# Transformer layer: rotary attention with relative bias, then routed column feed-forward

A Trainium2 kernel in raw Bass, and a series of changes to it. Each change is traced through the code, then its result is given.

The kernel processes 8 batches of 1024 tokens in 256-token chunks, four to a batch: normalization, query/key/value projections with rotation, attention by groups of four heads, and a feed-forward stage weighted by a per-token choice. Every engine walks one shared list, `order.stages`, and runs its own part of each stage in list order, with chunks of different stages overlapped. Tiles such as `stats`, `moments`, `y2` and `moments2` exist once and are rewritten for every chunk, while `x` and `turns` have two slots. Nothing is ordered automatically: each producer raises a counting semaphore and consumers and later writers wait for counts, in the stages below mostly derived from the chunk index, `n` for the front stages and `m` for the feed-forward stages.

## The inputs

The reference program's inputs, by name, type and shape:

~~~text
L0_attn_x: float32 [8, 1024, 256]
L0_attn_Wq: float32 [256, 256]
L0_attn_bq: float32 [256]
L0_attn_Wk: float32 [256, 256]
L0_attn_bk: float32 [256]
L0_attn_Wv: float32 [256, 256]
L0_attn_bv: float32 [256]
L0_attn_Wp: float32 [256, 256]
L0_attn_bp: float32 [256]
L0_attn_rel_bias_table: float32 [32, 16]
L0_ffn_col_emb: float32 [16, 256]
L0_ffn_gate_w1: float32 [256, 128]
L0_ffn_gate_b1: float32 [128]
L0_ffn_gate_w2: float32 [128, 16]
L0_ffn_gate_b2: float32 [16]
L0_ffn_W_cols: float32 [16, 256, 64]
L0_ffn_b_cols: float32 [16, 64]
L0_ffn_proj_w: float32 [1024, 256]
L0_ffn_proj_b: float32 [256]
L0_ffn_ln_g: float32 [256]
L0_ffn_ln_b: float32 [256]
~~~

## The kernel

This version passes the check below. Parts that the changes do not touch are left out, as marked.

~~~python
from contextlib import ExitStack
import numpy as np
import concourse.bass as bass
from concourse import mybir
from concourse.alu_op_type import AluOpType as ALU
F32 = mybir.dt.float32
BF16 = mybir.dt.bfloat16
ACT = mybir.ActivationFunctionType
AX = mybir.AxisListType
P = 128
B, T, C = 8, 1024, 256
H, D = 16, 16
GH = 4
NG = H // GH
NT = T // P
CT = 2
CH = CT * P
NC = T // CH
KC = C // P
E = 16
N = 64
EM = E * N // P
BUCKETS = 32
LOWEST = -3.0e38
OFF = -1.0e30
STACK = 6 * D
Q_PARTS = (0, 0, 0, 1, 1, 2)
K_PARTS = (0, 1, 2, 0, 1, 0)
LEAD = NG + 1
HALF = 512
EXTRA = E
QKV = 3 * C + EXTRA
STEPS = [
# ... lines 34 to 37 left out
NS = len(STEPS)
SLOTS = NS * GH
BIASED = [0, 1, 2, 6, 7, 8, 9]
LAST_STEP = (2, NS - 1)
RING = 3
PROBS = 4
SETUP = 4
ROW_TILES = [
# ... lines 46 to 53 left out
EARLY, LATE = range(3), range(3, len(ROW_TILES))
ALL_ROWS = [(h, k) for ks in (EARLY, LATE) for h in range(GH) for k in ks]
FIRST_LATE = (0, LATE[0])
MIDDLE, LAST = (3, 5, 6), (4, 7, 8, 9)
FIRST_ROWS = [(h, k) for ks in (EARLY, MIDDLE, LAST) for h in range(GH) for k in ks]
FIRST_MIDDLE, FIRST_LAST = (0, MIDDLE[0]), (0, LAST[0])
SHEARED = 32
PV_AFTER = 8
SPREAD = 4
SHEAR = 3 * P
N_OFF = 512
CHOSEN_STEPS = 8
NORM_STEPS = 5
M_PIECE = 2
C_PIECES = CT * EM // M_PIECE
N_PIECES = 2
BESIDE = {1: [('columns', 3)],
# ... lines 71 to 78 left out
          10: [('skip', None), ('rest_in', None)],
          11: [('qk_begun', 0), ('qk', 0)],
          12: [('load_q', None), ('v', 0)],
          15: [('qk_begun', 1)],
          16: [('qk', 1)],
          17: [('hidden', None)],
          19: [('v', 1)],
          21: [('gate', None), ('o_turn', 0)],
          23: [('cast', 0)],
          25: [('left', 0), ('middle', 0)],
          26: [('y_turn', 0)],
          28: [('load_k', None), ('project_begun', 0)],
          29: [('project', 0)],
          30: [('cast', 1)],
          31: [('left', 1)],
          32: [('y_turn', 1)],
          34: [('middle', 1)],
          35: [('project_begun', 1)],
          37: [('project', 1)]}
OPENING = [("columns", 0), ("columns", 1), ("columns", 2)]
NEURONS = [("neurons", (k, m)) for k in range(EM // N_PIECES) for m in range(N_PIECES)]
FIRST = ["stats", "center", "x_turn", "qk_begun 0", "qk 0", "qk_begun 1", "qk 1", "turn 1", "v 0", "v 1",
         "hidden", "gate"]
BETWEEN = ["next center", "cast 0", "left 0", "choose", "cast 1", "left 1", "next x_turn", "middle 0", "later stats", "tie",
           "middle 1", "next qk_begun 0", "next qk 0", "choice", "next qk_begun 1", "next qk 1", "next v 0",
           "next turn 1", "next v 1", "next hidden", "mask_turn", "next gate"]
CLOSING = [("load", None), ("load_v", None), ("neurons", (0, 0)), ("neurons", (0, 1)), ("pv", NS - 1), ("o_out", 1),
           ("neurons", (1, 0)), ("neurons", (1, 1)), ("neurons", (2, 0)), ("shift", None),
           ("stats", None), ("choose", None), ("neurons", (2, 1)), ("neurons", (3, 0)), ("finish", None),
           ("neurons", (3, 1)), ("tie", None), ("o_turn", 1), ("shift_turn", None), ("center", None)]
FRONT = {"x_turn", "qk_begun", "qk", "v", "hidden", "gate", "choose", "tie", "cast", "left", "middle"}
FRONT_AHEAD = {"stats", "center"}
FRONT_BEHIND = {"choice", "mask_turn"}
FFN = {"ffn_in", "skip", "neurons"}
FFN_LATER = {"columns", "y2_stats", "finish", "rest_in"}
BANKED = {"x_turn", "qk", "v", "gate", "mask_turn", "o_turn", "shift_turn",
          "columns", "y_turn", "project"}
PE_TIME = {"score": 2, "pv": 9, "columns": 9, "neurons": 10, "x_turn": 4, "qk": 9, "v": 9, "qk_begun": 9,
           "project_begun": 9, "hidden": 9, "mask_turn": 2, "o_turn": 4, "y_turn": 4,
           "project": 9}
DVE_TIME = {"score": 2, "center": 7, "qk": 7, "v": 5, "gate": 1, "choose": 3, "tie": 4, "choice": 3,
            "y2_stats": 10, "mask_turn": 3, "left": 6, "o_turn": 6, "project": 6, "finish": 7, "stats": 10}
def with_rows(plan, first, last, rows):
    spare, most = [], 0
    for at, (stage, arg) in enumerate(plan):
        if first <= at < last:
            dve = 8 if (stage, arg) == ("columns", C_PIECES - 1) else DVE_TIME.get(stage, 0)
            most += PE_TIME.get(stage, 0) - dve + (SPREAD if stage == "score" else 0)
        spare.append(most)
    whole, placed, out = max(spare[first:last]), 0, []
    for at, p in enumerate(plan):
        if at == first:
            out += [("row", row) for row in rows[:2]]
            placed = 2
        if at == last:
            out += [("row", row) for row in rows[placed:]]
            placed = len(rows)
        out.append(p)
        while first <= at < last and placed < len(rows) * spare[at] // whole:
            out.append(("row", rows[placed]))
            placed += 1
    return out
NEEDS = {"qk_begun": "x_turn", "qk": "x_turn", "v": "x_turn", "hidden": "x_turn",
         "project_begun": "y_turn", "project": "y_turn",
         "y_turn": "o_turn", "y2_stats": "columns"}
class Order:
    def __init__(self):
        self.stages, self.banks, self.rings, self.used = [], 0, 0, {}
    def add(self, stage, g, arg=None):
        needs = self.used.get(NEEDS.get(stage))
        if stage == "turn":
# ... lines 150 to 181 left out
        def here(stage):
            return (has_front if stage in FRONT
                    else batch + (g + LEAD + 1) // NC < B if stage in FRONT_AHEAD
                    else batch + (g + LEAD - 1) // NC < B if stage in FRONT_BEHIND else has_ffn if stage in FFN else has_later if stage in FFN_LATER
                    else has_next if stage in ("widen", "shift", "shift_turn")
                    else has_load if stage in ("load_q", "load_k", "load", "load_v")
                    else (g == NG - 1 or (g == 0 and batch > 0)) if stage in ("y_turn", "project_begun", "project")
                    else True)
# ... lines 190 to 202 left out
    def add(stage, g):
        stage, *arg = stage.removeprefix("next ").removeprefix("later ").split()
        o.add(stage, g, int(arg[0]) if arg else None)
    def between(g, beside):
        for stage in BETWEEN:
            at = g + {"next": 1, "later": 2}.get(stage.split()[0], 0)
            if at < 0:
                add(stage, at)
            for stage, at, arg in beside.get(stage, []):
                o.add(stage, at, arg)
    def spread(stages, rows):
        done = 0
        for at, (stage, g, arg) in enumerate(stages):
            o.add(stage, g, arg)
            upto = len(rows) * (at + 1) // len(stages)
            for row in rows[done:upto]:
                o.add("row", -1, row)
            done = upto
    def each(g, text):
        return [(stage, g, int(arg[0]) if arg else None) for stage, *arg in map(str.split, text.split(", "))]
# ... lines 223 to 242 left out
def layer_kernel(nc, a, out):
    ctx = ExitStack()
    with ctx:
        def sb(name, shape, dt=F32):
            return ctx.enter_context(nc.sbuf_tensor(name, shape, dt))
        def pb(name, shape, dt=F32):
            return ctx.enter_context(nc.psum_tensor(name, shape, dt))
        def sem(name):
            return ctx.enter_context(nc.semaphore(name))
        kept_d = nc.dram_tensor("kept_d", (B, NC, P, 2, CT * C), F32, kind="Internal").ap()
        parts_d = nc.dram_tensor("parts_d", (B, 3, 2 * KC, P, T), BF16, kind="Internal").ap()
        v_d = nc.dram_tensor("v_d", (B, P, NT, C), F32, kind="Internal").ap()
        rest_d = nc.dram_tensor("rest_d", (B, P, NT, C), F32, kind="Internal").ap()
        offsets_d = nc.dram_tensor("offsets_d", (2, H, N_OFF), F32, kind="Internal").ap()
        turns_d = nc.dram_tensor("turns_d", (NC, P, 2, CH), F32, kind="Internal").ap()
        sheared_d = nc.dram_tensor("sheared_d", (2, H, SHEARED, SHEAR), F32, kind="Internal").ap()
# ... lines 259 to 290 left out
        ffn_t = again[:, 1, :].rearrange("p (k n) -> p k n", n=CH)
        def normed(g):
            return (skip, ffn_t) if g == -LEAD else (xn, xn_t)
        rest = sb("rest", [P, CT, C])
# ... lines 295 to 415 left out
        def run(engine, body):
            banks, rings = 0, 0
            for order, b in parts_of_run:
                body(order.stages, b, (banks // 2 + SETUP, banks % 2), (rings, rings % RING))
                banks += order.banks
                rings += order.rings
        def bank_use(bank_n, use):
            return (use + bank_n[1]) % 2, bank_n[0] + (use + bank_n[1]) // 2
        def projected(b, g):
            return b if g == NG - 1 else b - 1
        def chunk_of(b, g):
            n = g + LEAD
            if isinstance(b, int) and b < 0:
                return n // NC, n % NC, n
            fb, c = b + n // NC, n % NC
            return fb, c, fb * NC + c
        def ffn_of(b, g, ahead):
            m = g + ahead
            if isinstance(b, int) and b < 0:
                return m // NC, m % NC, m
            fb, c = b + m // NC, m % NC
            return fb, c, fb * NC + c
        def next_group(b, g):
            ab, ag = (0, 0) if g < 0 else (b, g + 1) if g + 1 < NG else (b + 1, 0)
            return ab, ag, ab * NG + ag
        def loaded_group(b, g):
            tb, tg = (0, g + 2) if g < 0 else (b, g + 2) if g + 2 < NG else (b + 1, g + 2 - NG)
            return tb, tg, tb * NG + tg
        def wait(eng, s, value):
            if not isinstance(value, int) or value > 0:
                eng.wait_ge(s, value)
        def alone(eng):
            eng.sem_inc(counted, 1)
        def ropes(n, r):
            return n if n < NC else NC + 2 * (n - NC) + r
        def rotated(eng, n, r):
            if r == 1 and n < NC:
                eng.wait_ge(turn_step, n * 3 + 3)
            else:
                eng.wait_ge(rot_ready, ropes(n, r) + 1)
        def by_sin(n, r):
            return [(rot[:, r, s, :], qk[:, r, 1 - s, :], turns[:, n % 2, 1, :], ALU.mult) for s in range(KC)]
        def by_cos(n, r):
            cos = turns[:, n % 2, 0, :].rearrange("p (o t) -> p o t", o=1).to_broadcast((P, KC, CH))
            return qk[:, r], qk[:, r], cos, ALU.mult
        def added(r):
            return [(rot[:, r, s, :], qk[:, r, s, :], rot[:, r, s, :], op) for s, op in enumerate((ALU.subtract, ALU.add))]
        def sort_weights(eng, r):
            for k in range(KC):
                eng.tensor_copy(w_qkv[:, k, r * C:(r + 1) * C].rearrange("p (s e h) -> p s e h", s=2, h=H),
                                w_raw[:, r, k, :].rearrange("p (h s e) -> p s e h", s=2, h=H)).then_inc(sorted_ready[r], 1)
        block = ctx.enter_context(nc.Block())
        @block.sync
        def _(sp):
            def every(ap1d, n):
                return bass.AP(ap1d.tensor, 0, [[0, P], [1, n]])
            x_v = a["x"].rearrange("b (c t p) f -> b c p t f", c=NC, p=P)
            out_v = out.rearrange("b (c t p) f -> b c p t f", c=NC, p=P)
            def load_x(fb, c):
                wait(sp, xn_ready, fb * NC + c - 1)
                alone(sp)
                sp.dma_start(x[:, c % 2], x_v[fb, c]).then_inc(x_in[c % 2], 16)
# ... lines 478 to 509 left out
            def load_turns(n):
                sp.dma_start(turns[:, n % 2], turns_d[n % NC]).then_inc(turns_in[n % 2], 16)
# ... lines 512 to 524 left out
            def load_late(first, last):
                with nc.allow_non_contiguous_dma(reason="one bias per partition, once"):
                    for dst, src in late_weights[first:last]:
                        sp.dma_start(dst, src).then_inc(columns_in, 16)
            def load_near(r, near, first, last, landed):
                for p in range(0, P, SHEARED):
                    sp.dma_start(near[p:p + SHEARED, first:last, :],
                                 bass.AP(sheared_d.tensor, (r * H + first) * SHEARED * SHEAR + P - r - p,
                                         [[SHEAR - 1, SHEARED], [SHEARED * SHEAR, last - first], [1, 2 * P]])) \
                        .then_inc(landed, 16)
            def part_of(tb, i, at, tg, times):
                return bass.AP(parts_d.tensor, (((tb * 3 + i) * 2 * KC + at) * P + tg * GH) * T + times.start,
                               [[H * T, D], [T, GH], [1, times.stop - times.start]])
            def load_half(tb, tg, part, of, at, stack, landed):
                times = slice(part * HALF, (part + 1) * HALF)
                for r in range(2 * 3):
                    src = part_of(tb, of[r], at, tg, times)
                    sp.dma_start(stack[tg % 2][r * D:(r + 1) * D, :, times], src).then_inc(landed[tg % 2], 16)
            def body(stages, b, bank_n, ring_n):
                for stage, g, arg, banks, rings, needs in stages:
# ... lines 545 to 588 left out
                    elif stage == "load_v":
                        tb, tg, ti = loaded_group(b, g)
                        sp.wait_ge(v_out, (tb + 1) * (NC * 16))
                        alone(sp)
                        wait(sp, v_aug_ready, ti)
                        alone(sp)
                        sp.dma_start(v_in[:, :, :], v_d[tb, :, :, tg * GH * D:(tg + 1) * GH * D]) \
# ... lines 596 to 600 left out
                    elif stage == "x_turn":
                        if g > -LEAD:
                            sp.wait_ge(bank_drained[i], use + 2)
                            alone(sp)
                            sp.dma_start(kept_d[fb, c], kept[:, :, :]).then_inc(kept_out, 16)
                        if not isinstance(n, int) or n + 2 < B * NC:
                            load_x(*((fb, c + 2) if c + 2 < NC else (fb + 1, c + 2 - NC)))
# ... lines 608 to 620 left out
                    elif stage == "ffn_in":
                        mb, mc, m = ffn_of(b, g, 2)
                        sp.wait_ge(kept_out, m * 16)
                        alone(sp)
                        wait(sp, moments2_ready, m)
                        alone(sp)
                        sp.dma_start(again[:, :, :], kept_d[mb, mc]).then_inc(kept_in, 16)
                    elif stage == "rest_in":
                        mb, mc, m = ffn_of(b, g, 1)
                        wait(sp, rest_out, m * 16)
                        alone(sp)
                        sp.dma_start(rest[:, :, :], x_v[mb, mc]).then_inc(x_again, 16)
                    elif stage == "keep_rest":
                        mb, mc, m = ffn_of(b, g, 0)
                        sp.wait_ge(rest_all, m + 1)
                        alone(sp)
                        sp.dma_start(rest_d[mb, :, mc * CT:(mc + 1) * CT, :], rest[:, :, :]).then_inc(rest_out, 16)
                    elif stage == "shift_turn":
                        sp.wait_ge(bank_drained[i], use + 2)
# ... lines 640 to 666 left out
            sp.wait_ge(rest_out, B * NC * 16)
            sp.wait_ge(kept_out, (B * NC - 1) * 16)
        @block.gpsimd
        def _(pool):
# ... lines 671 to 673 left out
            for k, (dst, value) in enumerate(fills):
                wait(pool, filled, k)
                pool.memset(dst, value).then_inc(filled, 1)
            pool.wait_ge(filled, FILLS)
# ... lines 678 to 680 left out
            pool.wait_ge(embedded, 1)
            pool.tensor_scalar(norm[0:E, 1, 0:1], norm[0:E, 0, 0:1], 1e-24, None, ALU.max).then_inc(embedded, 1)
            pool.wait_ge(embedded, 2)
            pool.tensor_tensor(norm[0:E, 2, 0:1], norm[0:E, 1, 0:1], power[0:E, 0:1], ALU.pow) \
                .then_inc(embedded, 1)
            pool.wait_ge(embedded, 4)
            def body(stages, b, bank_n, ring_n):
                for stage, g, arg, banks, rings, needs in stages:
                    fb, c, n = chunk_of(b, g)
                    i, use = bank_use(bank_n, banks)
                    bank = bank_pair[i]
                    tile_n = ring_n[0] + rings
                    ab, ag, gi = next_group(b, g)
                    if stage == "stats":
                        wait(pool, rstd_ready, n)
                        pool.wait_ge(moments_ready, n + 1)
                        alone(pool)
                        pool.tensor_scalar(norm[:, 0, :], moments[:, :, 1], 1e-5, None, ALU.add) \
                            .then_inc(norm_step, 1)
                        pool.wait_ge(norm_step, n * NORM_STEPS + 1)
                        pool.tensor_tensor(rstd[:, :], norm[:, 0, :], power[:, :], ALU.pow) \
                            .then_inc(rstd_ready, 1)
                    elif stage == "finish":
                        mb, mc, m = ffn_of(b, g, 1)
                        pool.wait_ge(y2n_ready, m + 1)
                        for t in range(CT):
                            ins = pool.tensor_tensor(y2n[:, t, :], y2n[:, t, :], gain[:, :], ALU.mult)
                        ins.then_inc(scaled, 1)
                        pool.wait_ge(scaled, m + 1)
                        pool.wait_ge(rest_ready, m + 1)
                        pool.tensor_tensor(rest[:, :, :], rest[:, :, :], y2n[:, :, :], ALU.add) \
                            .then_inc(rest_all, 1)
                    elif stage == "x_turn":
                        pool.wait_ge(rstd_ready, n + 1)
                        pool.wait_ge(norm_step, n * NORM_STEPS + 1)
                        pool.tensor_tensor(norm[:, 1, :], rstd[:, :], rstd[:, :], ALU.mult).then_inc(norm_step, 1)
                        pool.wait_ge(norm_step, n * NORM_STEPS + 2)
                        pool.tensor_tensor(norm[:, 2, :], norm[:, 1, :], moments[:, :, 1], ALU.mult) \
                            .then_inc(norm_step, 1)
                        pool.wait_ge(norm_step, n * NORM_STEPS + 3)
                        alone(pool)
                        pool.tensor_scalar(norm[:, 3, :], norm[:, 2, :], float(C), 1e-24, ALU.mult, ALU.max) \
                            .then_inc(norm_step, 1)
                        pool.wait_ge(norm_step, n * NORM_STEPS + 4)
                        alone(pool)
                        wait(pool, chosen, n * CHOSEN_STEPS - (CHOSEN_STEPS - 1))
                        pool.tensor_tensor(norm[:, 4, :], norm[:, 3, :], power[:, :], ALU.pow) \
                            .then_inc(norm_step, 1)
                    elif stage == "skip":
                        mb, mc, m = ffn_of(b, g, 2)
                        if g == -2:
                            pool.wait_ge(weights_in, LOADS * 16)
                            pool.tensor_tensor(b_rest[:, :], b_rest[:, :], result[:, 0, 0, :], ALU.add) \
                                .then_inc(rest_bias, 1)
                            pool.wait_ge(rest_bias, 1)
                            pool.wait_ge(xn_ready, 1)
                        wait(pool, kept_in, m * 16)
                        for t in range(CT):
                            ins = pool.tensor_tensor(skip[:, t, :], skip[:, t, :], b_proj[:, :], ALU.add)
                        ins.then_inc(skip_ready, 1)
                    elif stage == "qk":
# ... lines 742 to 745 left out
                        pool.wait_ge(turns_in[n % 2], (n // 2 + 1) * 16)
                        wait(pool, left_ready, n * KC + (arg + 1 - KC))
                        for operands in by_sin(n, arg):
                            ins = pool.tensor_tensor(*operands)
# ... lines 750 to 762 left out
                    elif stage == "middle":
                        t = arg
                        pool.wait_ge(mid_ready, n * CT + (t + 1))
                        wait(pool, parts_out[2], n * 16)
                        pool.tensor_tensor(parts[2][:, KC * t:KC * t + KC, :], qk[:, t],
                                           parts[1][:, KC * t:KC * t + KC, :], ALU.subtract).then_inc(lo_ready, 1)
                    elif stage == "widen":
                        if g == -1:
                            pool.wait_ge(padded, PADS)
                        pool.wait_ge(v_in_done, gi * 16 + 16)
                        wait(pool, probs_used, (gi - 1) * NS + PROBS)
                        alone(pool)
                        pool.tensor_copy(v_aug[ag % 2][:, :, :, 0:D],
                                         v_in[:, :, :].rearrange("p t (h d) -> p t h d", d=D)) \
                            .then_inc(v_aug_ready, 1)
                    elif stage == "y2_stats":
                        mb, mc, m = ffn_of(b, g, 1)
                        wait(pool, rstd2_ready, m)
                        pool.wait_ge(moments2_ready, m + 1)
                        alone(pool)
                        pool.tensor_scalar(norm[:, 5, :], moments2[:, :, 1], 1e-5, None, ALU.add) \
                            .then_inc(norm2_step, 1)
                        pool.wait_ge(norm2_step, m + 1)
                        pool.tensor_tensor(rstd2[:, :], norm[:, 5, :], power[:, :], ALU.pow) \
                            .then_inc(rstd2_ready, 1)
            run(pool, body)
        @block.scalar
        def _(act):
# ... lines 791 to 793 left out
            act.sem_inc(o_out, 1)
            act.dma_start(qk[0:BUCKETS + 1, :, :], a["offset_picks"]).then_inc(setup_in, 16)
            act.dma_start(y2[0:BUCKETS, 0, 0:H], a["rel_bias_table"]).then_inc(setup_in, 16)
            act.dma_start(act_t[0:E, 0, :], a["col_emb"]).then_inc(setup_in, 16)
            act.dma_start(ident[:, :], a["ident"]).then_inc(setup_in, 16)
# ... lines 799 to 819 left out
            def body(stages, b, bank_n, ring_n):
                for stage, g, arg, banks, rings, needs in stages:
# ... lines 822 to 844 left out
                    elif stage == "x_turn":
                        act.wait_ge(bank_filled[i], use + 1)
                        wait(act, kept_out, (n - 1) * 16)
                        for t in range(CT):
                            ins = act.activation(normed(g)[1][:, :, t * P:(t + 1) * P],
# ... lines 850 to 865 left out
                    elif stage == "cast":
                        rotated(act, n, arg)
                        wait(act, parts_out[0], n * 16)
                        act.activation(parts[0][:, KC * arg:KC * arg + KC, :], rot[:, arg], ACT.Copy).then_inc(hi_ready, 1)
                    elif stage == "middle":
                        t = arg
                        act.wait_ge(left_ready, n * KC + (t + 1))
                        wait(act, parts_out[1], n * 16)
                        act.activation(parts[1][:, KC * t:KC * t + KC, :], qk[:, t], ACT.Copy).then_inc(mid_ready, 1)
                    elif stage == "mask_turn":
                        act.wait_ge(bank_filled[i], use + 1)
                        act.activation(others_t[:, c, :], bank[0:E, 0:CH], ACT.Copy).then_inc(bank_drained[i], 1)
                    elif stage == "shift_turn":
                        act.wait_ge(bank_filled[i], use + 1)
                        wait(act, shift_in, gi * 48)
                        act.activation(shift_t[:, :], bank[:, :].bitcast(BF16)[0:3 * GH * NT, 0:P], ACT.Copy) \
                            .then_inc(bank_drained[i], 1)
# ... lines 883 to 900 left out
        def _(pe):
# ... lines 902 to 925 left out
            def body(stages, b, bank_n, ring_n):
                for stage, g, arg, banks, rings, needs in stages:
# ... lines 928 to 932 left out
                    G = b * NG + g
# ... lines 934 to 985 left out
                    elif stage == "x_turn":
                        pe.wait_ge(xn_ready, n + 1)
                        for t in range(CT):
                            for k in range(KC):
# ... lines 990 to 1032 left out
                    elif stage == "neurons":
# ... lines 1034 to 1037 left out
                        if arg == (0, 0):
                            wait(pe, kept_in, m_at * 16)
                        if m == 0:
                            pe.wait_ge(ring_drained, tile_n + 1)
# ... lines 1042 to 1079 left out
        def _(dve):
# ... lines 1081 to 1096 left out
            dve.wait_ge(embedded, 3)
            dve.tensor_scalar(y2n[0:E, 1, :], emb, norm[0:E, 2, 0:1], None, ALU.mult).then_inc(embedded, 1)
            dve.wait_ge(filled, FILLS)
            dve.wait_ge(bank_filled[0], SETUP)
            dve.wait_ge(bank_filled[1], 1)
            def each(col):
                return col.rearrange("p (t o) -> p t o", o=1).to_broadcast((P, CT, E))
            def body(stages, b, bank_n, ring_n):
                for stage, g, arg, banks, rings, needs in stages:
# ... lines 1106 to 1126 left out
                    elif stage == "row":
# ... lines 1128 to 1133 left out
                        if at == 0:
                            wait(dve, shift_step, gi * 6)
                            alone(dve)
                        dve.wait_ge(rows_filled, i + 1)
# ... lines 1138 to 1152 left out
                    elif stage == "shift":
# ... lines 1154 to 1159 left out
                        step(2)
                        dve.tensor_tensor(shift_l[:, 0, :], shift[:, :], shift_p[:, 0, :], ALU.subtract) \
                            .then_inc(shift_step, 1)
                        step(3)
                        dve.tensor_copy(shift_p[:, 1, :], shift_l[:, 0, :]).then_inc(shift_step, 1)
                        step(4)
                        dve.tensor_tensor(shift_l[:, 1, :], shift_l[:, 0, :], shift_p[:, 1, :], ALU.subtract) \
                            .then_inc(shift_step, 1)
                        step(5)
                        dve.tensor_copy(shift_p[:, 2, :], shift_l[:, 1, :]).then_inc(shift_step, 1)
                    elif stage == "o_turn":
                        k = b * (2 * NG) + (2 * g + arg)
                        o4 = bank[:, :].rearrange("p (i h e) -> p i h e", h=GH, e=32)
                        dve.wait_ge(bank_filled[i], use + 1)
                        dve.reciprocal(inv[:, :, :], o4[:, :, :, D]).then_inc(inv_ready, 1)
                        dve.wait_ge(inv_ready, k + 2)
                        dst = y[:, arg * 4:(arg + 1) * 4, g * GH * D:(g + 1) * GH * D]
                        dve.tensor_tensor(dst.rearrange("p i (h d) -> p i h d", d=D), o4[:, :, :, 0:D],
                                          inv[:, :, :].rearrange("p i (h o) -> p i h o", o=1)
                                          .to_broadcast((P, 4, GH, D)), ALU.mult).then_inc(bank_drained[i], 1)
                    elif stage == "stats":
                        dve.wait_ge(x_in[c % 2], (fb * (NC // 2) + (c // 2 + 1)) * 16)
                        for t in range(CT):
                            ins = dve.bn_stats(stats[:, t, :], x[:, c % 2, t, :])
                        ins.then_inc(stats_done, 1)
                        dve.wait_ge(stats_done, n + 1)
                        alone(dve)
                        wait(dve, norm_step, n * NORM_STEPS - 2)
                        alone(dve)
                        for t in range(CT):
                            ins = dve.bn_aggr(moments[:, t, :], stats[:, t, :])
                        ins.then_inc(moments_ready, 1)
                    elif stage == "center":
                        dve.wait_ge(rstd_ready, n + 1)
                        wait(dve, kept_out, (n - 1) * 16)
                        for t in range(CT):
                            ins = dve.tensor_scalar(normed(g)[0][:, t, :], x[:, c % 2, t, :], moments[:, t, 0:1],
                                                    rstd[:, t:t + 1], ALU.subtract, ALU.mult)
                        ins.then_inc(xn_ready, 1)
                    elif stage == "qk":
                        dve.wait_ge(bank_filled[i], use + 1)
                        if g == -LEAD:
                            dve.wait_ge(qk_weights_in, QK_LOADS * 16)
                        wait(dve, lo_ready, n * KC + (arg + 1 - KC))
                        for s in range(KC):
                            ins = dve.tensor_scalar(qk[:, arg, s, :], bank[:, s * CH:(s + 1) * CH],
                                                    b_qk[:, arg * KC + s:arg * KC + s + 1], None, ALU.add)
                        ins.then_inc(bank_drained[i], 1)
                    elif stage == "turn":
                        i, use = bank_use(bank_n, needs)
                        dve.wait_ge(bank_drained[i], use + 2)
                        dve.wait_ge(turns_in[n % 2], (n // 2 + 1) * 16)
                        wait(dve, left_ready, n * KC)
                        for operands in by_sin(n, 1):
                            ins = dve.tensor_tensor(*operands)
                        ins.then_inc(turn_step, 1)
                        dve.wait_ge(turn_step, n * 3 + 1)
# ... lines 1217 to 1221 left out
                    elif stage == "v":
                        dve.wait_ge(bank_filled[i], use + 1)
                        if g == -LEAD and arg == 0:
                            dve.wait_ge(weights_in, LOADS * 16)
                        wait(dve, v_out, n * 16)
                        dve.tensor_tensor(v[:, arg, :], bank[:, 0:C], b_v[:, :], ALU.add) \
                            .then_inc(v_ready, 1)
                        dve.wait_ge(norm_step, n * NORM_STEPS + 5)
                        dve.tensor_scalar(like[:, arg, :], bank[:, C:C + E], norm[:, 4, arg:arg + 1], 0.5,
                                          ALU.mult, ALU.add).then_inc(bank_drained[i], 1)
                    elif stage == "gate":
                        dve.wait_ge(bank_filled[i], use + 1)
# ... lines 1234 to 1236 left out
                    elif stage == "choose":
                        step = lambda k: dve.wait_ge(chosen, n * CHOSEN_STEPS + k)
                        dve.wait_ge(tanh_ready, n + 1)
                        dve.scalar_tensor_tensor(out=logits[:, :, :], in0=gate_th[:, :, :], scalar=0.5,
                                                 in1=like[:, :, :], op0=ALU.mult, op1=ALU.add).then_inc(chosen, 1)
                        step(1)
                        dve.tensor_reduce(top[:, :], logits[:, :, :], AX.X, ALU.max).then_inc(chosen, 1)
                    elif stage == "tie":
                        step = lambda k: dve.wait_ge(chosen, n * CHOSEN_STEPS + k)
                        step(2)
                        dve.tensor_tensor(tied[:, :, :], logits[:, :, :], each(top[:, :]), ALU.is_equal) \
                            .then_inc(chosen, 1)
                        dve.tensor_tensor(below[:, :, :], logits[:, :, :], each(top[:, :]), ALU.subtract) \
                            .then_inc(chosen, 1)
                        step(3)
                        dve.tensor_tensor(ranked[:, :, :], tied[:, :, :],
                                          rank[:, :].rearrange("p (o e) -> p o e", o=1).to_broadcast((P, CT, E)),
                                          ALU.mult).then_inc(chosen, 1)
                    elif stage == "choice":
                        step = lambda k: dve.wait_ge(chosen, n * CHOSEN_STEPS + k)
                        step(5)
                        dve.tensor_reduce(first[:, :], ranked[:, :, :], AX.X, ALU.max).then_inc(chosen, 1)
                        step(6)
                        dve.tensor_tensor(others[:, :, :], ranked[:, :, :], each(first[:, :]), ALU.not_equal) \
                            .then_inc(chosen, 1)
                    elif stage == "mask_turn":
                        dve.wait_ge(share_ready, n + 1)
                        dve.tensor_reduce(total[:, :], shares[:, :, :], AX.X, ALU.add).then_inc(chosen, 1)
                        dve.wait_ge(chosen, n * CHOSEN_STEPS + 8)
                        dve.reciprocal(weight[:, c, :], total[:, :]).then_inc(weight_ready, 1)
                    elif stage == "left":
                        dve.wait_ge(hi_ready, n * KC + (arg + 1))
                        dve.tensor_tensor(qk[:, arg], rot[:, arg], parts[0][:, KC * arg:KC * arg + KC, :], ALU.subtract) \
                            .then_inc(left_ready, 1)
                    elif stage == "columns" and arg == C_PIECES - 1:
                        dve.wait_ge(bank_filled[i], use + 1)
                        mb, mc, m = ffn_of(b, g, 1)
                        dve.wait_ge(weight_ready, m + 1)
                        dve.wait_ge(skip_ready, m + 1)
                        for t in range(CT):
                            ins = dve.scalar_tensor_tensor(out=y2[:, t, :], in0=bank[:, t * C:(t + 1) * C],
                                                           scalar=weight[:, mc, t:t + 1], in1=skip[:, t, :],
                                                           op0=ALU.mult, op1=ALU.add)
                        ins.then_inc(bank_drained[i], 1)
                    elif stage == "y2_stats":
                        i, use = bank_use(bank_n, needs)
                        dve.wait_ge(bank_drained[i], use + 2)
                        for t in range(CT):
                            ins = dve.bn_stats(stats2[:, t, :], y2[:, t, :])
                        ins.then_inc(stats2_done, 1)
                        dve.wait_ge(stats2_done, ffn_of(b, g, 1)[2] + 1)
                        alone(dve)
                        for t in range(CT):
                            ins = dve.bn_aggr(moments2[:, t, :], stats2[:, t, :])
                        ins.then_inc(moments2_ready, 1)
                    elif stage == "finish":
                        mb, mc, m = ffn_of(b, g, 1)
                        dve.wait_ge(rstd2_ready, m + 1)
                        wait(dve, rest_all, m)
                        for t in range(CT):
                            ins = dve.tensor_scalar(y2n[:, t, :], y2[:, t, :], moments2[:, t, 0:1],
                                                    rstd2[:, t:t + 1], ALU.subtract, ALU.mult)
                        ins.then_inc(y2n_ready, 1)
                    elif stage == "project":
                        dve.wait_ge(bank_filled[i], use + 1)
                        dve.wait_ge(rest_in_done[arg % 2], projected(b, g) * (NC // 2 * 16) + (arg // 2 + 1) * 16)
                        sum_ = result[:, arg % 2].rearrange("p t n -> p (t n)")
                        dve.tensor_tensor(sum_, bank[:, :], sum_, ALU.add) \
                            .then_inc(bank_drained[i], 1)
            run(dve, body)
SETUP_LOADS = 6
QK_LOADS = 6
LOADS = 11
LATE_LOADS = KC + 3
NEAR_LOADS = 3 * P // SHEARED
FILLS = 5
PADS = 4
_INS = {
    "x": "L0_attn_x", "Wq": "L0_attn_Wq", "bq": "L0_attn_bq", "Wk": "L0_attn_Wk", "bk": "L0_attn_bk",
    "Wv": "L0_attn_Wv", "bv": "L0_attn_bv", "Wp": "L0_attn_Wp", "bp": "L0_attn_bp",
    "rel_bias_table": "L0_attn_rel_bias_table", "col_emb": "L0_ffn_col_emb", "gate_w1": "L0_ffn_gate_w1",
# ... lines 1318 to 1321 left out
def shape_constants():
    f = np.float32
    freq = f(1.0) / f(10000.0) ** (np.arange(0, D, 2, dtype=f) / f(D))
    angle = np.arange(T, dtype=f)[:, None] * freq.astype(f)[None, :]
    cos, sin = np.cos(angle).astype(f), np.sin(angle).astype(f)
    rotary = np.stack([cos, sin, -sin], axis=1).reshape(NT, P, 3, D // 2).transpose(1, 0, 2, 3)
# ... lines 1328 to 1346 left out
def kernel(**inputs):
# ... lines 1348 to 1352 left out
    for name, arr in list(given.items()) + list(shape_constants().items()):
        arrays[f"in_{name}_dram"] = arr
        args[name] = nc.dram_tensor(f"in_{name}_dram", arr.shape, mybir.dt.from_np(arr.dtype),
                                    kind="ExternalInput").ap()
    out = nc.dram_tensor("out_0_dram", (B, T, C), F32, kind="ExternalOutput").ap()
# ... lines 1358 to 1361 left out
~~~

## The check

Each version is built for the chip and then run in the instruction-level simulator with its race detector on. The run must end, and the outputs must be finite and agree with the reference within bounds. A version can fail by a data race (a PSUM bank conflict among them), a semaphore race, a deadlock, NaN or inf, wrong values, a read of memory that it has not written, or a refusal by the build. The simulator fills memory that was never written with NaN and refuses most reads of bytes that still belong to an earlier tile.

## Change 1, to the kernel above

~~~diff
--- before.py
+++ after.py
@@ -104,8 +104,8 @@
            "next turn 1", "next v 1", "next hidden", "mask_turn", "next gate"]
 CLOSING = [("load", None), ("load_v", None), ("neurons", (0, 0)), ("neurons", (0, 1)), ("pv", NS - 1), ("o_out", 1),
            ("neurons", (1, 0)), ("neurons", (1, 1)), ("neurons", (2, 0)), ("shift", None),
-           ("stats", None), ("choose", None), ("neurons", (2, 1)), ("neurons", (3, 0)), ("finish", None),
-           ("neurons", (3, 1)), ("tie", None), ("o_turn", 1), ("shift_turn", None), ("center", None)]
+           ("stats", None), ("center", None), ("choose", None), ("neurons", (2, 1)), ("neurons", (3, 0)), ("finish", None),
+           ("neurons", (3, 1)), ("tie", None), ("o_turn", 1), ("shift_turn", None)]
 FRONT = {"x_turn", "qk_begun", "qk", "v", "hidden", "gate", "choose", "tie", "cast", "left", "middle"}
 FRONT_AHEAD = {"stats", "center"}
 FRONT_BEHIND = {"choice", "mask_turn"}
@@ -116,8 +116,8 @@
 PE_TIME = {"score": 2, "pv": 9, "columns": 9, "neurons": 10, "x_turn": 4, "qk": 9, "v": 9, "qk_begun": 9,
            "project_begun": 9, "hidden": 9, "mask_turn": 2, "o_turn": 4, "y_turn": 4,
            "project": 9}
-DVE_TIME = {"score": 2, "center": 7, "qk": 7, "v": 5, "gate": 1, "choose": 3, "tie": 4, "choice": 3,
-            "y2_stats": 10, "mask_turn": 3, "left": 6, "o_turn": 6, "project": 6, "finish": 7, "stats": 10}
+DVE_TIME = {"score": 2, "qk": 7, "v": 5, "gate": 1, "choose": 3, "tie": 4, "choice": 3,
+            "y2_stats": 10, "mask_turn": 3, "left": 6, "o_turn": 6, "project": 6, "stats": 10}
 def with_rows(plan, first, last, rows):
     spare, most = [], 0
     for at, (stage, arg) in enumerate(plan):
@@ -700,8 +700,21 @@
                         pool.wait_ge(norm_step, n * NORM_STEPS + 1)
                         pool.tensor_tensor(rstd[:, :], norm[:, 0, :], power[:, :], ALU.pow) \
                             .then_inc(rstd_ready, 1)
+                    elif stage == "center":
+                        pool.wait_ge(rstd_ready, n + 1)
+                        wait(pool, kept_out, (n - 1) * 16)
+                        for t in range(CT):
+                            ins = pool.tensor_scalar(normed(g)[0][:, t, :], x[:, c % 2, t, :], moments[:, t, 0:1],
+                                                     rstd[:, t:t + 1], ALU.subtract, ALU.mult)
+                        ins.then_inc(xn_ready, 1)
                     elif stage == "finish":
                         mb, mc, m = ffn_of(b, g, 1)
+                        pool.wait_ge(rstd2_ready, m + 1)
+                        wait(pool, rest_all, m)
+                        for t in range(CT):
+                            ins = pool.tensor_scalar(y2n[:, t, :], y2[:, t, :], moments2[:, t, 0:1],
+                                                     rstd2[:, t:t + 1], ALU.subtract, ALU.mult)
+                        ins.then_inc(y2n_ready, 1)
                         pool.wait_ge(y2n_ready, m + 1)
                         for t in range(CT):
                             ins = pool.tensor_tensor(y2n[:, t, :], y2n[:, t, :], gain[:, :], ALU.mult)
@@ -1179,6 +1192,7 @@
                                           .to_broadcast((P, 4, GH, D)), ALU.mult).then_inc(bank_drained[i], 1)
                     elif stage == "stats":
                         dve.wait_ge(x_in[c % 2], (fb * (NC // 2) + (c // 2 + 1)) * 16)
+                        wait(dve, moments_ready, n)
                         for t in range(CT):
                             ins = dve.bn_stats(stats[:, t, :], x[:, c % 2, t, :])
                         ins.then_inc(stats_done, 1)
@@ -1186,16 +1200,11 @@
                         alone(dve)
                         wait(dve, norm_step, n * NORM_STEPS - 2)
                         alone(dve)
+                        wait(dve, xn_ready, n)
+                        alone(dve)
                         for t in range(CT):
                             ins = dve.bn_aggr(moments[:, t, :], stats[:, t, :])
                         ins.then_inc(moments_ready, 1)
-                    elif stage == "center":
-                        dve.wait_ge(rstd_ready, n + 1)
-                        wait(dve, kept_out, (n - 1) * 16)
-                        for t in range(CT):
-                            ins = dve.tensor_scalar(normed(g)[0][:, t, :], x[:, c % 2, t, :], moments[:, t, 0:1],
-                                                    rstd[:, t:t + 1], ALU.subtract, ALU.mult)
-                        ins.then_inc(xn_ready, 1)
                     elif stage == "qk":
                         dve.wait_ge(bank_filled[i], use + 1)
                         if g == -LEAD:
@@ -1273,6 +1282,7 @@
                         mb, mc, m = ffn_of(b, g, 1)
                         dve.wait_ge(weight_ready, m + 1)
                         dve.wait_ge(skip_ready, m + 1)
+                        wait(dve, y2n_ready, m)
                         for t in range(CT):
                             ins = dve.scalar_tensor_tensor(out=y2[:, t, :], in0=bank[:, t * C:(t + 1) * C],
                                                            scalar=weight[:, mc, t:t + 1], in1=skip[:, t, :],
@@ -1289,14 +1299,6 @@
                         for t in range(CT):
                             ins = dve.bn_aggr(moments2[:, t, :], stats2[:, t, :])
                         ins.then_inc(moments2_ready, 1)
-                    elif stage == "finish":
-                        mb, mc, m = ffn_of(b, g, 1)
-                        dve.wait_ge(rstd2_ready, m + 1)
-                        wait(dve, rest_all, m)
-                        for t in range(CT):
-                            ins = dve.tensor_scalar(y2n[:, t, :], y2[:, t, :], moments2[:, t, 0:1],
-                                                    rstd2[:, t:t + 1], ALU.subtract, ALU.mult)
-                        ins.then_inc(y2n_ready, 1)
                     elif stage == "project":
                         dve.wait_ge(bank_filled[i], use + 1)
                         dve.wait_ge(rest_in_done[arg % 2], projected(b, g) * (NC // 2 * 16) + (arg // 2 + 1) * 16)
~~~

The change moves `center` and the normalizing half of `finish` from the vector engine to gpsimd, brings `center` forward in `CLOSING`, edits `DVE_TIME`, and adds waits on `moments_ready`, `xn_ready` and `y2n_ready`. Two things are to be checked: whether each rewrite of `y2`, `moments`, `stats2` and `moments2` follows its last read, and whether gpsimd can satisfy every wait in its new stage order.

Gpsimd's `finish` of chunk `m - 1` reads `y2` and `moments2`, then raises `y2n_ready` to `m`. The last `columns` piece of chunk `m` takes `wait(dve, y2n_ready, m)` before writing `y2`, and `y2_stats`, tied to `columns` by `NEEDS`, follows on the vector queue. That `finish` needed `rstd2_ready` at `m`, raised after gpsimd saw `moments2_ready` at `m`, so `bn_aggr` had finished reading `stats2`. `moments` of chunk `n - 1` is last read by `center`, raising `xn_ready` to `n`, and by the third norm step, raising `norm_step` to 5(n - 1) + 3, which is `n * NORM_STEPS - 2`. `bn_aggr` waits on both, and `bn_stats` waits for `moments_ready` at `n` before it rewrites `stats`. Each rewrite follows its last read.

All engines walk one list. `center` needs `rstd_ready` from gpsimd's own `stats` just before it, and `kept_out` from the preceding chunk's `x_turn`. `finish` raises `y2n_ready` and `scaled` itself; `rstd2_ready` comes from gpsimd's earlier `y2_stats`, `rest_all` from the preceding `finish`, and the `rest_ready` wait keeps its place. None of these looks to a later stage.

Verdict: it passes the check.

Result: the version passed the check.

## Change 2, on top of change 1

~~~diff
--- before.py
+++ after.py
@@ -1200,8 +1200,6 @@
                         alone(dve)
                         wait(dve, norm_step, n * NORM_STEPS - 2)
                         alone(dve)
-                        wait(dve, xn_ready, n)
-                        alone(dve)
                         for t in range(CT):
                             ins = dve.bn_aggr(moments[:, t, :], stats[:, t, :])
                         ins.then_inc(moments_ready, 1)
@@ -1291,6 +1289,7 @@
                     elif stage == "y2_stats":
                         i, use = bank_use(bank_n, needs)
                         dve.wait_ge(bank_drained[i], use + 2)
+                        wait(dve, moments2_ready, ffn_of(b, g, 1)[2])
                         for t in range(CT):
                             ins = dve.bn_stats(stats2[:, t, :], y2[:, t, :])
                         ins.then_inc(stats2_done, 1)
~~~

The change drops the vector engine's wait on `xn_ready` before `bn_aggr` writes `moments`, and adds a wait on `moments2_ready` before `bn_stats` writes `stats2`. Two things are to be checked: whether the remaining `norm_step` wait places that write after gpsimd's `center` of the preceding chunk has read `moments`, and whether `moments2_ready` has reached the awaited count at every `y2_stats`.

`wait(dve, norm_step, n * NORM_STEPS - 2)` asks for 5(n - 1) + 3, which is 3 for chunk 1. Of the five increments per chunk, the first is in gpsimd's `stats` and the third is the product into `norm[:, 2, :]` in `x_turn`. `FIRST` and `BETWEEN` list `center` before `x_turn`, `CLOSING` runs it one chunk ahead (`FRONT_AHEAD`), and the tensor engine's `x_turn` opens with `pe.wait_ge(xn_ready, n + 1)`, so gpsimd issues `center` first. By the Trainium skill's GPSIMD Engine Reference, a core starts an instruction after finishing its share of the one before, and an instruction completes when all eight cores are done. The awaited count therefore means that both `tensor_scalar` instructions of `center` for chunk `n - 1` have read `moments`.

`moments2_ready` rises once per `y2_stats`, on its second `bn_aggr`. `ffn_of(b, g, 1)[2]` is `m`, the index that `stats2_done` uses with 1 added. Stages 0 to `m - 1` stand earlier on the same vector queue and give exactly `m` increments; at `m` = 0 the helper `wait` emits nothing. The added wait is always met.

Verdict: it passes the check.

Result: the version passed the check.

## Change 3, on top of change 1

~~~diff
--- before.py
+++ after.py
@@ -1192,7 +1192,6 @@
                                           .to_broadcast((P, 4, GH, D)), ALU.mult).then_inc(bank_drained[i], 1)
                     elif stage == "stats":
                         dve.wait_ge(x_in[c % 2], (fb * (NC // 2) + (c // 2 + 1)) * 16)
-                        wait(dve, moments_ready, n)
                         for t in range(CT):
                             ins = dve.bn_stats(stats[:, t, :], x[:, c % 2, t, :])
                         ins.then_inc(stats_done, 1)
@@ -1291,6 +1290,7 @@
                     elif stage == "y2_stats":
                         i, use = bank_use(bank_n, needs)
                         dve.wait_ge(bank_drained[i], use + 2)
+                        wait(dve, moments2_ready, ffn_of(b, g, 1)[2])
                         for t in range(CT):
                             ins = dve.bn_stats(stats2[:, t, :], y2[:, t, :])
                         ins.then_inc(stats2_done, 1)
~~~

The change removes the wait on `moments_ready` before `bn_stats` writes `stats`, and adds a wait on `moments2_ready` before `bn_stats` writes `stats2`. Two things are to be checked: whether some other wait on the vector engine orders the preceding chunk's `bn_aggr` read of `stats` before that write, and whether the count awaited on `moments2_ready` is always reached by earlier `y2_stats` stages.

Each `stats` stage writes `stats` with two `bn_stats` and reads it with two `bn_aggr`, the second raising `moments_ready` to `n + 1`. For chunk 1 the only wait left in the stage before the write is on `x_in[1]` at 16, which SP's load raises; the waits on `stats_done` and `norm_step` stand after it. In the printed lines `moments_ready` is now awaited by gpsimd alone. Its news returns to the vector engine through `bank_filled` in `qk` or `norm_step` in `v`, since `center` runs on gpsimd. `between` gives "later stats" `g + 2` and lists it ahead of "next qk 0" at `g + 1`, so statistics run ahead of the preceding chunk's `qk` and `v`. Chunk 0 is the first, so no older chunk's stages supply a path. Chunk 1 rewrites `stats` with chunk 0's `bn_aggr` read unordered.

The added wait asks `moments2_ready` for `m`, which the `m` earlier `y2_stats` stages supply. The Trainium skill's VectorE page measures staleness for reads after writes; this write after a read on one FIFO queue breaks the check's ordering rule.

Verdict: it fails with a data race.

Result: the version failed with a data race.

~~~text
RaceCondition: Single-core race (core 0)
WRITE(stats) without proper synchronization with prior op READ(stats) which is DVE instruction #13, but this WRITE is only synchronized with DVE instructions through #12.
Prior Instruction I-21632 : DVE BNStatsAggregate out=[dt.float32@moments_set:[[4, 128], [1, 2]]] in=[dt.float32@stats_set:[[12, 128], [1, 6]]] 
Current Instruction I-21635 : DVE BNStats wait:S[x_in1]>=16 out=[dt.float32@stats_set:[[12, 128], [1, 6]]] in=[dt.float32@x_set+512:[[1024, 128], [1, 256]]] 
~~~

## Change 4, on top of change 1

This one passes the check and is taken as given; later changes start from it.

~~~diff
--- before.py
+++ after.py
@@ -1291,6 +1291,7 @@
                     elif stage == "y2_stats":
                         i, use = bank_use(bank_n, needs)
                         dve.wait_ge(bank_drained[i], use + 2)
+                        wait(dve, moments2_ready, ffn_of(b, g, 1)[2])
                         for t in range(CT):
                             ins = dve.bn_stats(stats2[:, t, :], y2[:, t, :])
                         ins.then_inc(stats2_done, 1)
~~~

## Change 5, on top of change 4

~~~diff
--- before.py
+++ after.py
@@ -104,8 +104,8 @@
            "next turn 1", "next v 1", "next hidden", "mask_turn", "next gate"]
 CLOSING = [("load", None), ("load_v", None), ("neurons", (0, 0)), ("neurons", (0, 1)), ("pv", NS - 1), ("o_out", 1),
            ("neurons", (1, 0)), ("neurons", (1, 1)), ("neurons", (2, 0)), ("shift", None),
-           ("stats", None), ("center", None), ("choose", None), ("neurons", (2, 1)), ("neurons", (3, 0)), ("finish", None),
-           ("neurons", (3, 1)), ("tie", None), ("o_turn", 1), ("shift_turn", None)]
+           ("stats", None), ("choose", None), ("neurons", (2, 1)), ("neurons", (3, 0)), ("finish", None),
+           ("neurons", (3, 1)), ("tie", None), ("o_turn", 1), ("shift_turn", None), ("center", None)]
 FRONT = {"x_turn", "qk_begun", "qk", "v", "hidden", "gate", "choose", "tie", "cast", "left", "middle"}
 FRONT_AHEAD = {"stats", "center"}
 FRONT_BEHIND = {"choice", "mask_turn"}
~~~

The change moves `center` in `CLOSING` from just after `stats` back to the end, so gpsimd runs it after `finish`. Two things are to be checked: whether gpsimd can pass the `y2n_ready`, `scaled` and `rest_ready` waits of `finish` without anything that depends on that later `center`, and whether `x`, `moments` and `rstd` still hold its chunk's values when `center` reads them.

In `CLOSING` gpsimd now meets `stats`, then `finish`, then `center`. `finish` for `m` waits on `rstd2_ready`, raised by gpsimd's earlier `y2_stats`, and on `rest_all` at `m` from the preceding `finish`; it raises `y2n_ready` and `scaled` itself. `rest_ready` concerns the tile that `rest_in` fills at step 10, and SP's waits there lead to `rest_out` and `rest_all`. The later `center` of chunk `n` raises only `xn_ready`, to `n + 1`. That count is wanted by the tensor engine's `x_turn` of chunk `n`, by the load of chunk `n + 2`, and by `stats` of chunk `n + 1`, all later in the list. `finish` waits on none of them.

The load into slot `c % 2` for chunk `n + 2` takes `wait(sp, xn_ready, fb * NC + c - 1)`, which is `n + 1`, so `x` stays until `center` has read it. `bn_aggr` of chunk `n + 1` takes `wait(dve, xn_ready, n)` with its own index, again `n + 1`, so `moments` stays. Gpsimd rewrites `rstd` only after `moments_ready` reaches `n + 2`, which follows that `bn_aggr`. All three tiles still hold chunk `n`.

Verdict: it passes the check.

Result: the version passed the check.

## Change 6, on top of change 4

~~~diff
--- before.py
+++ after.py
@@ -1282,7 +1282,6 @@
                         mb, mc, m = ffn_of(b, g, 1)
                         dve.wait_ge(weight_ready, m + 1)
                         dve.wait_ge(skip_ready, m + 1)
-                        wait(dve, y2n_ready, m)
                         for t in range(CT):
                             ins = dve.scalar_tensor_tensor(out=y2[:, t, :], in0=bank[:, t * C:(t + 1) * C],
                                                            scalar=weight[:, mc, t:t + 1], in1=skip[:, t, :],
~~~

The change removes the vector engine's wait on `y2n_ready` before the last `columns` piece writes `y2`. Two things are to be checked: whether some remaining wait orders gpsimd's `finish` read of the preceding chunk's `y2` before that write, and whether `bn_aggr` in `y2_stats` rewrites `moments2` only after the same `finish` has read it.

Gpsimd's `finish` of chunk `m - 1` reads `y2[:, t, :]` in two `tensor_scalar` instructions, and `y2n_ready` at `m` is what reports them done. The vector engine's last `columns` piece of chunk `m` writes `y2` after three remaining waits: `bank_filled[i]` from the tensor engine, `weight_ready` from its own `mask_turn`, and `skip_ready` at `m + 1`. The last is gpsimd's, but it belongs to `skip`, where `ffn_of(b, g, 2)` puts chunk `m` in group `m - 2` at step 10. `finish`, with `ffn_of(b, g, 1)`, handles chunk `m - 1` in the `CLOSING` of that same group, after it. So for chunk 1 `skip_ready` can reach 2 before `finish` of chunk 0 has been issued, and the vector engine may overwrite `y2` while gpsimd is still to read it. Chunk 0 is then normalized from chunk 1's values.

`moments2` loses that guard too: in `y2_stats`, `bn_aggr` stands behind waits on `bank_drained[i]`, `moments2_ready` and `stats2_done`, none raised by `finish`. `NEEDS` puts `y2_stats` behind `columns`, so the write of `y2` is met first.

Verdict: it fails with a data race.

Result: the version failed with a data race.

~~~text
RaceCondition: Single-core race (core 0)
WRITE(y2) without proper synchronization with prior op READ(y2) which is Pool instruction #107, but this WRITE is only synchronized with Pool instructions through #104.
Prior Instruction I-3013 :  PL TensorScalarPtr wait:S[rstd2_ready]>=1 out=[dt.float32@y2n_set:[[512, 128], [1, 256]]] in=[dt.float32@y2_set:[[512, 128], [1, 256]], dt.float32@moments2_set:[[4, 128], [1, 1]], dt.float32@rstd2_set:[[2, 128], [1, 1]]] op0=AluOpType.subtract reverse0=False op1=AluOpType.mult reverse1=False apply_transpose=False is_tensor_scalar_addr=False is_scalar_tensor_tensor=False is_tensor_tensor_scan=False negate_second_output=False 
[cut]
~~~
